# A change to a kernel

A Trainium2 kernel in raw Bass. Each change is traced through the code before it is run; then its result is given, and at the end why.

## The inputs

From the reference program:

~~~python
kernel_name = 'mk_decoder_postln_d1_seqx_r8_f287f1'
~~~

The reference program's inputs, by name, type and shape:

~~~text
x: float32 [32, 64, 128]
ctx_1024: float32 [32, 64, 128]
L0_attn_wq_sem: float32 [128, 64]
L0_attn_wk_sem: float32 [128, 64]
L0_attn_wq_geo: float32 [128, 64]
L0_attn_wk_geo: float32 [128, 64]
L0_attn_wv: float32 [128, 128]
L0_attn_wo: float32 [128, 128]
L0_attn_k_sem_null: float32 [64]
L0_attn_k_geo_null: float32 [64]
L0_attn_v_null: float32 [128]
L0_xattn_Wq: float32 [128, 128]
L0_xattn_bq: float32 [128]
L0_xattn_Wk: float32 [128, 128]
L0_xattn_bk: float32 [128]
L0_xattn_Wv: float32 [128, 128]
L0_xattn_bv: float32 [128]
L0_xattn_Wo: float32 [128, 128]
L0_xattn_bo: float32 [128]
L0_ffn_W1: float32 [8, 128, 512]
L0_ffn_b1: float32 [8, 512]
L0_ffn_W2: float32 [8, 512, 128]
L0_ffn_b2: float32 [8, 128]
L0_ffn_Wr: float32 [128, 8]
L0_ffn_br: float32 [8]
~~~

## The kernel

This version passes the check below. Parts that the changes do not touch are left out, as marked.

~~~python
from contextlib import ExitStack
import numpy as np
import concourse.bass as bass
from concourse import mybir
ALU = mybir.AluOpType
ACT = mybir.ActivationFunctionType
AX = mybir.AxisListType
F32 = mybir.dt.float32
BF16 = mybir.dt.bfloat16
I32 = mybir.dt.int32
U32 = mybir.dt.uint32
P = 128
B, T, D = 32, 64, 128
H, HD = 16, 8
E, F = 8, 512
NT = B * T // P
BPT = P // T
EPS = 1e-5
STRIPS, HPS = 4, 4
FC = F // P
SLOTS = (NT * P + E * (P - 1)) // P
PAD_ROWS = NT + 1
REGION = PAD_ROWS * P
ROW = D + 2
NO_TOKEN = 1 << 20
WROW = F + FC
SCALE = 0.5
RING = 6
PAIR = 2 * (HD + 1)
KW = T + 1
EXT = D + E
UCOLS = E + 2 * BPT * 4
CHUNK = 3
CONSTS = [("ident", 128), ("cos8", 8), ("sin4", 4), ("strip_head", 4), ("causal", T),
# ... lines 35 to 41 left out
NCONST = _at
FIRST_CONSTS, SECOND_CONSTS = COL["center"][0], COL["tap_of"][0]
def routed_at(t):
    return max(t + 2, 5 + t // 2)
# ... lines 46 to 54 left out
    def part(self, k):
        return slice(self.first + 2 * k, min(self.first + 2 * k + 2, self.first + self.size))
GROUPS = [Group(0, 0, 4), Group(1, 4, 4), Group(2, 8, 2), Group(3, 10, 2), Group(4, 12, 2), Group(5, 14, 2)]
for _g in GROUPS[1:]:
    _g.wide_before = GROUPS[_g.n - 1].wide_before + (GROUPS[_g.n - 1].parts > 1)
LAST = GROUPS[-1]
STEPS = LAST.mixed_at + LAST.more + 4
def due(step, lag):
    return [g for g in GROUPS if g.ready + lag == step]
def due_mixed(step, lag):
    return [g for g in GROUPS if g.mixed_at + g.more + lag == step]
def first_mixed_in(step):
    return [g for g in GROUPS if g.mixed_at == step]
def second_mixed_in(step):
    return [g for g in GROUPS if g.more and g.mixed_at + 1 == step]
def routed_in(step):
    return [t for t in range(NT) if routed_at(t) == step]
class Tile:
    def __init__(self, c, i=None, U=1):
        self.c, self.i, self.U = c, i, U
        self.n = c if i is None else i * U + c
    def __add__(self, k):
        return Tile(self.c + k, self.i, self.U)
    def ring(self, size):
        return self.c % size
    def turn(self, size):
        return self.c // size if self.i is None else self.i * (self.U // size) + self.c // size
def run_steps(eng, step, total, U, tail):
    looped = (total - tail) // U
    with eng.Fori(0, looped) as i:
        for c in range(U):
            step(Tile(c, i, U), False)
    for n in range(looped * U, total):
        step(Tile(n), True)
def decoder_layer(nc, a, out):
    with ExitStack() as ctx:
        def sb(name, shape, dt=F32):
            return ctx.enter_context(nc.sbuf_tensor(name, shape, dt))
        def sem(name):
            return ctx.enter_context(nc.semaphore(name))
        rows_dram = nc.dram_tensor("token_rows", (E * REGION + P, ROW), F32, kind="Internal").ap()
        ps = ctx.enter_context(nc.psum_tensor("ps", [P, 8, 512], F32))
# ... lines 97 to 103 left out
        vnull_bc, woT = sb("vnull_bc", [P, P]), sb("woT", [P, P])
# ... lines 105 to 110 left out
        def const(name, parts=P):
            lo, hi = COL[name]
            return consts[0:parts, lo:hi]
        ident = const("ident")
# ... lines 115 to 117 left out
        vnull = sb("vnull", [P, H * (HD + 1)])
        wvoT, wqc, bvo_col = sb("wvoT", [P, P]), sb("wqc", [P, P]), sb("bvo_col", [P, 1])
        wvo, bvo = sb("wvo", [P, EXT]), sb("bvo", [P, EXT])
        sk_taps = sb("sk_taps", [P, B, 8])
        x_route, a_route = sb("x_route", [P, NT, UCOLS]), sb("a_route", [P, NT, UCOLS])
        mean_bias = sb("mean_bias", [P, NT, 8])
        routed = sb("routed", [P, NT, UCOLS])
        xT = sb("xT", [P, NT, P])
        roped, rope_b = sb("roped", [P, 4, 256]), sb("rope_b", [P, 4, 128])
        qkT, k4 = sb("qkT", [P, 2, 2 * P]), sb("k4", [P, 2, BPT, HPS, KW])
        v_blocks = sb("v_blocks", [P, 4, BPT * 8 * PAIR])
        row_max = sb("row_max", [P, 2, H])
        probs, null_e = sb("probs", [P, 2, H * T + H]), sb("null_e", [P, 2, H])
        probsT = sb("probsT", [P, 2, 8, P])
        null_v = sb("null_v", [P, 2, H * (HD + 1)])
        rden, attn, attnT = sb("rden", [P, 2, H]), sb("attn", [P, 2, P]), sb("attnT", [P, NT, P])
        y_all = sb("y_all", [P, NT, D])
        x1, y2 = sb("x1", [P, NT, D + UCOLS]), sb("y2", [P, NT, EXT])
        stats, mv = sb("stats", [P, NT, 6]), sb("mv", [P, NT, 2])
        square_sum = sb("square_sum", [P, NT])
        var_eps, rstd, shift = sb("var_eps", [P, 2, NT]), sb("rstd", [P, 2, NT]), sb("shift", [P, NT])
        sumT, skT = sb("sumT", [P, B]), sb("skT", [P, B])
        w_max, w_rec, w_sum = sb("w_max", [P, NT]), sb("w_rec", [P, NT]), sb("w_sum", [P, NT])
        w_tok, w_taps = sb("w_tok", [P, NT, 8]), sb("w_taps", [P, 4, 8, 8])
# ... lines 142 to 151 left out
        e_f, e_i = sb("e_f", [P, SLOTS]), sb("e_i", [P, SLOTS], I32)
        gelu_first = sb("gelu_first", [P, 1])
        g_rows = sb("g_rows", [P, RING, ROW])
        z_token = sb("z_token", [P, RING, 1], I32)
        gxT, gelT = sb("gxT", [P, 2, P]), sb("gelT", [P, 2, F])
        z, z_stats, z_mv, z_rstd = sb("z", [P, 2, D]), sb("z_stats", [P, 2, 6]), sb("z_mv", [P, 2, 2]), sb("z_rstd", [P, 2, 2])
        z_out = sb("z_out", [P, RING, D])
        S = {name: sem(name) for name in """
            wqk_in consts_in center_in late_consts_in router_in weights_in wv_in cols_in vnull_in wo_in x_in0 x_in1 x_in2 x_in3 x_in4 x_in5 x_in6
            x_all_in ctxT_in ffn_in ids_in pads_made pads_in zero_made mask_ready blocks_clear blocks_zero knull_ready vnull_ready
            proj_done rope_b_done rope_done v_done qkT_ready k4_ready
            v_ready null_e_ready scored used0 used1 max_ready probsT_done probsT_ready null_v_ready attn_done attn_w attn_r
            attn_ready attnT_done attnT_ready wo_done wo_used stats_ready
            folds1_done folds1_ready folds2_done folds2_ready wvo_ready ctx_sums sk_done bq_ready sk_ready sk_taps_ready
            x_route_done x_route_ready a_route_done a_route_ready bias_done bias_ready
            cw_done cw_taken cw_ready ranks_in
            routed_done routed_ready agg_ready eps_ready rstd_ready shift_ready x1_ready scaled_ready
            mean_done m_max m_sub m_exp m_sum m_rec taps_ready perm_ready wnorm_ready circ_ready
            mix_a_done mix_b_done y2_a_ready y2_b_ready squared
            eps2_ready rstd2_ready x2_ready lg_ready lmax_ready ld_ready lex_ready
            lsum_ready gate_ready eqr_ready first_ready onehot_ready ranks_done counts_done ranks_taken
# ... lines 173 to 177 left out
        X_LOADS = [(0, 1), (1, 2), (2, 3), (3, 4), (4, 8), (8, 12), (12, 16)]
        x_in = [S[f"x_in{k}"] for k, (lo, hi) in enumerate(X_LOADS) for _ in range(lo, hi)]
        def count_first(eng, *values):
            values = [v if isinstance(v, int) else eng.to_reg(v) for v in values]
            eng.wait_ge(S["consts_in"], 16)
            return values if len(values) > 1 else values[0]
        class SlotValues:
            def __init__(self, eng, name, table, highest):
                self.eng, self.table, self.highest = eng, table, highest
                self.regs = [eng.alloc_register(f"{name}{r}") for r in range(RING)]
            def load(self, first, n=RING):
                regs = [self.regs[(first.c + k) % RING] for k in range(n)]
                self.eng.reg_load(regs, self.table[0:1, bass.ds(first.n, n)])
            def of(self, t):
                return nc.snap(self.regs[t.ring(RING)], min_val=0, max_val=self.highest)
        used = [S[f"used{half}"] for half in range(2)]
        gathered = [S[f"gathered{r}"] for r in range(RING)]
        stored = [S[f"out_st{r}"] for r in range(RING)]
        w1_in = [S[f"w1_in{r}"] for r in range(RING)]
        strips_ps = ps[:, 0:STRIPS, 0:HPS * KW].rearrange("p s (h k) -> p s h k", k=KW)
        turned_ps = ps[:, 4, :]
        wo_ps, routed_ps = ps[:, 5, 256:384], ps[:, 5, 384:512]
        attn_ps, free6 = ps[:, 6, 0:H * (HD + 1)], ps[:, 6, 144:512]
        qkT_ps, v_ps, attnT_ps = ps[:, 7, 0:256], ps[:, 7, 256:384], ps[:, 7, 384:512]
        counts_ps = ps[:, 2, 0:E]
        def proj_ps(t):
            return ps[:, {1: 6, 2: 4}.get(t, 5), 0:256]
        def alone(step):
            return step >= NT
        def late(g):
            return alone(g.ready + 1)
        def mean_ps(g):
            return ps[:, 0, 0:8 * g.size] if alone(g.ready + 1) else free6[:, 272:272 + 8 * g.size]
        def mix_ps(g, k):
            n = EXT * (g.part(k).stop - g.part(k).start)
            return ps[:, 1, 0:n] if alone(g.mixed_at) else free6[:, 0:n]
        def ranks_ps(g):
            return ps[:, 3, 0:E * g.size] if alone(g.mixed_at + g.more + 2) else free6[:, 304:304 + E * g.size]
        def scale_routed(eng, ops, g):
            eng.wait_ge(S["rstd_ready"], g.n + 1)
            eng.wait_ge(S["routed_ready"], g.ready - routed_at(0) + 1)
            ops.tensor_tensor(x1[:, g.span, D:], routed[:, g.span, :], rstd[:, 0, g.span].unsqueeze(2).to_broadcast([P, g.size, UCOLS]),
                              ALU.mult).then_inc(S["scaled_ready"], 1)
        def taps(eng, ops, g):
            eng.wait_ge(S["m_exp"], g.n + 1)
            shape = [P, g.size, 8, 8]
            ops.tensor_tensor(w_taps[:, 0:g.size, :, :], w_tok[:, g.span, :].unsqueeze(2).to_broadcast(shape),
                              const("tap_of").rearrange("p (r c) -> p r c", c=8).unsqueeze(1).to_broadcast(shape),
                              ALU.mult).then_inc(S["taps_ready"], 1)
        def circulants(eng, ops, g):
            eng.wait_ge(S["perm_ready"], g.n + 1)
            eng.wait_ge(S["m_rec"], g.n + 1)
            ops.tensor_tensor(w_norm[:, g.span, :], w_perm[:, g.span, :],
                              w_rec[:, g.span].unsqueeze(2).to_broadcast([P, g.size, 8]), ALU.mult).then_inc(S["wnorm_ready"], 1)
            eng.wait_ge(S["wnorm_ready"], g.n + 1)
            shape = [P, g.size, 16, 8]
            ops.tensor_tensor(circ[:, g.span, :].rearrange("p t (a r) -> p t a r", r=8),
                              const("band").rearrange("p (a r) -> p a r", r=8).unsqueeze(1).to_broadcast(shape),
                              w_norm[:, g.span, :].unsqueeze(2).to_broadcast(shape), ALU.mult).then_inc(S["circ_ready"], 1)
        block = ctx.enter_context(nc.Block())
        @block.sync
        def _(sp):
            def load_x(k):
                lo, hi = X_LOADS[k]
                sp.dma_start(xT[:, lo:hi, :], a["xT"][:, lo * P:hi * P].rearrange("d (t p) -> d t p", p=P)).then_inc(S[f"x_in{k}"], 16)
# ... lines 243 to 264 left out
            def fill_region(e):
                region = rows_dram[e * REGION:(e + 1) * REGION, :].rearrange("(p k) w -> p k w", k=PAD_ROWS)
                sp.dma_start(region, pad_rows[:, :, :]).then_inc(S["pads_in"], 16)
            sp.wait_ge(S["pads_made"], 2)
            sp.dma_start(rows_dram[E * REGION:, :], pad_rows[:, 0, :]).then_inc(S["pads_in"], 16)
            for e in range(E):
                fill_region(e)
            sp.dma_start(w2[:, :], a["w2"]).then_inc(S["ffn_in"], 16)
            sp.dma_start(b2_bc[:, :], a["b2"].partition_broadcast(P)).then_inc(S["ffn_in"], 16)
            slot_rows = SlotValues(sp, "row", row_at, E * REGION)
            slot_experts = SlotValues(sp, "w1_of", e_i, E - 1)
            def load_rows(t, static):
                r = t.ring(RING)
                if not static or t.c >= RING:
                    sp.wait_ge(S["token_taken"], t.n - (RING - 1))
                sp.dma_start(g_rows[:, r, :], rows_dram[bass.ds(slot_rows.of(t), P), :]).then_inc(gathered[r], 16)
            def load_w1(t, static):
                r = t.ring(RING)
                if not static or t.c >= RING:
                    sp.wait_ge(S["gel_ready"], (t.n - (RING - 1)) * 2)
                sp.dma_start(w1[:, r, :], a["w1"][bass.ds(slot_experts.of(t) * P, P), :]).then_inc(w1_in[r], 16)
# ... lines 286 to 305 left out
        def _(pool):
            def rope_add(t):
                pool.wait_ge(S["rope_b_done"], t + 1)
                r = t % 4
                ra = roped[:, r, :].rearrange("p (h c) -> p h c", c=HD)[:, :, 0:4]
                nc.gpsimd.tensor_tensor(ra, ra, rope_b[:, r, :].rearrange("p (h c) -> p h c", c=4), ALU.add).then_inc(S["rope_done"], 1)
            def k_blocks(t):
                pool.wait_ge(S["qkT_ready"], t + 1)
                r = t % 2
                src = qkT[:, r, P:2 * P].rearrange("p (b k) -> p b k", b=BPT).unsqueeze(2).to_broadcast([P, BPT, HPS, T])
                m = const("strip_head").unsqueeze(1).unsqueeze(3).to_broadcast([P, BPT, HPS, T])
                nc.gpsimd.tensor_tensor(k4[:, r, :, :, 0:T], src, m, ALU.mult).then_inc(S["k4_ready"], 1)
            def null_values(t):
                pool.wait_ge(S["null_e_ready"], t + 1)
                if t >= 2:
                    pool.wait_ge(S["attn_w"], t - 1)
                r = t % 2
                nc.gpsimd.tensor_tensor(null_v[:, r, :].rearrange("p (h w) -> p h w", w=HD + 1),
                                        null_e[:, r, :].unsqueeze(2).to_broadcast([P, H, HD + 1]),
                                        vnull[:, :].rearrange("p (h w) -> p h w", w=HD + 1), ALU.mult).then_inc(S["null_v_ready"], 1)
            def inverse_std(g):
                pool.wait_ge(S["eps_ready"], g.n + 1)
                nc.gpsimd.tensor_tensor(rstd[:, 0, g.span], var_eps[:, 0, g.span], const("minus_half")[:, g.span], ALU.pow).then_inc(S["rstd_ready"], 1)
            def second_inverse_std(g):
                pool.wait_ge(S["squared"], g.first + g.size)
                nc.gpsimd.tensor_scalar(var_eps[:, 1, g.span], square_sum[:, g.span], 1.0 / D, EPS, ALU.mult, ALU.add).then_inc(S["eps2_ready"], 1)
                pool.wait_ge(S["eps2_ready"], g.n + 1)
                nc.gpsimd.tensor_tensor(rstd[:, 1, g.span], var_eps[:, 1, g.span], const("minus_half")[:, g.span], ALU.pow).then_inc(S["rstd2_ready"], 1)
            def context_bias(c):
                pool.wait_ge(S["cw_taken"], c + 1)
                cw_c = cw[:, CHUNK * c:min(CHUNK * c + CHUNK, NT), :]
                nc.gpsimd.tensor_tensor(cw_c, cw_c, bvo[:, :].unsqueeze(1).to_broadcast(list(cw_c.shape)), ALU.add).then_inc(S["cw_ready"], 1)
            def scatter(g):
                pool.wait_ge(S["slots_ready"], g.n + 1)
                pool.wait_ge(S["gate_ready"], g.n + 1)
                pool.wait_ge(S["x2_ready"], g.first + g.size)
                for t in g.tiles:
                    pool.indirect_dma_start(out=rows_dram, out_offset=bass.IndirectOffsetOnAxis(ap=slots[:, t:t + 1], axis=0),
                                            in_=rows[:, t, :], in_offset=None, bounds_check=E * REGION - 1,
                                            oob_is_err=False).then_inc(S["scattered"], 16)
            nc.gpsimd.memset(pad_rows[:, :, 0:D + 1], 0.0).then_inc(S["pads_made"], 1)
            nc.gpsimd.memset(pad_rows[:, :, D + 1:D + 2].bitcast(I32), NO_TOKEN).then_inc(S["pads_made"], 1)
            rope_add(0)
            rope_add(1)
            pool.wait_ge(S["consts_in"], 16)
            k_blocks(0)
            rope_add(2)
            k_blocks(1)
            k_blocks(2)
            pool.wait_ge(S["vnull_ready"], 1)
            for t in range(STEPS):
                for g in due(t, 1):
                    inverse_std(g)
                for g in due_mixed(t, 1):
                    second_inverse_std(g)
                for g in due(t, 1):
                    if not late(g):
                        scale_routed(pool, nc.gpsimd, g)
                if t + 3 < NT:
                    rope_add(t + 3)
                if t < NT:
                    null_values(t)
                for g in due(t, 2):
                    if not late(g):
                        circulants(pool, nc.gpsimd, g)
                if due_mixed(t, 3) == GROUPS[0:1]:
                    pool.wait_ge(S["pads_in"], 16 * (E + 1))
                for g in due_mixed(t, 3):
                    scatter(g)
                if t + 3 < NT:
                    k_blocks(t + 3)
                if t == 2:
                    pool.wait_ge(S["wvo_ready"], 1)
                if 2 <= t and CHUNK * (t - 2) < NT:
                    context_bias(t - 2)
                if t == 3:
                    pool.wait_ge(S["late_consts_in"], 16)
                    pool.wait_ge(S["ids_in"], 16)
                    nc.gpsimd.tensor_copy(rows[:, :, D + 1:D + 2].bitcast(I32).squeeze(2), token_ids[:, :])
                for g in due(t, 1):
                    if not late(g):
                        taps(pool, nc.gpsimd, g)
            def deviation(t):
                r = t.ring(2)
                turn = count_first(pool, t.n + 1)
                pool.wait_ge(S["z_eps"], turn)
                nc.gpsimd.tensor_tensor(z_rstd[:, r, 1:2], z_rstd[:, r, 0:1], const("minus_half")[:, 0:1], ALU.pow).then_inc(S["z_rs"], 1)
            def store(t):
                q = t.ring(RING)
                turn = count_first(pool, t.n + 1)
                pool.wait_ge(S["z_ready"], turn)
                pool.indirect_dma_start(out=out, out_offset=bass.IndirectOffsetOnAxis(ap=z_token[:, q, :].bitcast(U32), axis=0),
                                        in_=z_out[:, q, :], in_offset=None, bounds_check=NT * P - 1,
                                        oob_is_err=False).then_inc(stored[q], 16)
            deviation(Tile(0))
            def finish_tile(t, static):
                deviation(t + 1)
                store(t)
            run_steps(pool, finish_tile, SLOTS - 1, RING, 0)
            store(Tile(SLOTS - 1))
            for r in range(RING):
                pool.wait_ge(stored[r], 16 * ((SLOTS - 1 - r) // RING + 1))
        @block.tensor
        def _(pe):
            def project(t):
                pe.wait_ge(x_in[t], 16)
                if t >= 3:
                    pe.wait_ge(S["rope_b_done"], t)
                if t >= 7:
                    pe.wait_ge(S["wo_used"], t - 6)
                nc.tensor.matmul(proj_ps(t), xT[:, t, :], wqk[:, :], start=True, stop=True).then_inc(S["proj_done"], 1)
            def turn_qk(t):
                r = t % 4
                pe.wait_ge(S["rope_done"], t + 1)
                if t >= 1:
                    pe.wait_ge(S["v_ready"], t)
                if t >= 5:
                    pe.wait_ge(S["attnT_ready"], t - 4)
                nc.tensor.transpose(qkT_ps[:, 0:128], roped[:, r, 0:128], ident)
                nc.tensor.transpose(qkT_ps[:, 128:256], roped[:, r, 128:256], ident)
                for b in range(BPT):
                    for half in range(2):
                        heads = wv[:, :].rearrange("d (g two w) -> d two g w", two=2, w=HD)[:, half, :, :]
                        last = nc.tensor.matmul(v_ps[64 * half:64 * half + 64, b * T:(b + 1) * T], xT[:, t, b * T:(b + 1) * T],
                                                heads, start=True, stop=True)
                last.then_inc(S["v_done"], 1)
            def scores(t):
                r = t % 2
                if t >= 1:
                    pe.wait_ge(used[0], t)
                    pe.wait_ge(used[1], t)
                for s in range(STRIPS):
                    for b in range(BPT):
                        k = b if s < 2 else 1 - b
                        rows_k = slice(64 * k, 64 * k + 64)
                        nc.tensor.matmul(ps[b * T:(b + 1) * T, s, 0:HPS * KW], ident_b[rows_k, rows_k],
                                         causal_b[rows_k, :].unsqueeze(1).to_broadcast([T, HPS, KW]),
                                         start=True, stop=False, skip_group_check=True)
                pe.wait_ge(S["k4_ready"], t + 1)
                for s in range(STRIPS):
                    rows_s = slice(32 * s, 32 * s + 32)
                    for b in range(BPT):
                        last = nc.tensor.matmul(ps[b * T:(b + 1) * T, s, 0:HPS * KW], qkT[rows_s, r, b * T:(b + 1) * T],
                                                k4[rows_s, r, b, :, :].rearrange("p h k -> p (h k)"),
                                                start=False, stop=True, skip_group_check=True)
                last.then_inc(S["scored"], 1)
            def turn_probs(t, half):
                r = t % 2
                pe.wait_ge(used[half], t + 1)
                if t + half >= 1:
                    pe.wait_ge(S["probsT_ready"], t * 2 + half)
                for c in range(4 * half, 4 * half + 4):
                    last = nc.tensor.transpose(turned_ps[:, (c % 4) * P:(c % 4 + 1) * P], probs[:, r, c * P:(c + 1) * P], ident)
                last.then_inc(S["probsT_done"], 1)
            def mix_values(t):
                r = t % 2
                pe.wait_ge(S["probsT_ready"], t * 2 + 2)
                pe.wait_ge(S["v_ready"], t + 1)
                for c in range(8):
                    for b in range(BPT):
                        at = PAIR * (8 * b + c)
                        last = nc.tensor.matmul(ps[b * T:(b + 1) * T, 6, PAIR * c:PAIR * (c + 1)], probsT[:, r, c, b * T:(b + 1) * T],
                                                v_blocks[:, t % 4, at:at + PAIR], start=True, stop=True)
                last.then_inc(S["attn_done"], 1)
            def turn_attn(t):
                pe.wait_ge(S["attn_ready"], t + 1)
                pe.wait_ge(S["v_ready"], min(t + 5, NT))
                if t >= 1:
                    pe.wait_ge(S["attnT_ready"], t)
                nc.tensor.transpose(attnT_ps, attn[:, t % 2, :], ident).then_inc(S["attnT_done"], 1)
            def project_out(t):
                pe.wait_ge(S["attnT_ready"], t + 1)
                if t >= 1:
                    pe.wait_ge(S["wo_used"], t)
                pe.wait_ge(S["rope_b_done"], min(t + 6, NT))
                nc.tensor.matmul(wo_ps, attnT[:, t, :], wo[:, :], start=True, stop=True).then_inc(S["wo_done"], 1)
            def weight_folds():
                pe.wait_ge(S["weights_in"], 48)
                pe.wait_ge(S["center_in"], 16)
                pe.wait_ge(S["cols_in"], 16)
                nc.tensor.matmul(free6[:, 0:128], xattn_w[:, 3, :], xattn_w[:, 2, :], start=True, stop=True)
                nc.tensor.matmul(free6[:, 128:256], xattn_w[:, 0, :], const("center"), start=True, stop=True)
                nc.tensor.matmul(free6[:, 256:257], xattn_w[:, 3, :], cols[:, 3:4], start=True, stop=True)
                nc.tensor.matmul(free6[:, 264:264 + E], const("center"), wr[:, :], start=True, stop=True).then_inc(S["folds1_done"], 1)
            def centered_folds():
                center_wr = consts[:, COL["center"][0]:COL["wr_room"][1]]
                pe.wait_ge(S["folds1_ready"], 4)
                nc.tensor.matmul(free6[:, 0:EXT], wvoT[:, :], center_wr, start=True, stop=True)
                nc.tensor.matmul(free6[:, EXT:2 * EXT], bvo_col[:, 0:1].to_broadcast([P, P]), center_wr, start=True, stop=True)
                nc.tensor.matmul(free6[:, 2 * EXT:2 * EXT + E], woT[:, :], const("wr_room"), start=True, stop=True).then_inc(S["folds2_done"], 1)
            def context_keys():
                pe.wait_ge(S["ctx_sums"], 4)
                pe.wait_ge(S["folds2_ready"], 2)
                nc.tensor.matmul(free6[:, 0:B], xattn_w[:, 1, :], sumT[:, :], start=True, stop=True).then_inc(S["sk_done"], 1)
            def route_of_x():
                pe.wait_ge(S["sk_taps_ready"], 1)
                nc.tensor.matmul(free6[:, 0:256], wqc[:, :], sk_taps[:, :, :].rearrange("p b c -> p (b c)"), start=True, stop=True).then_inc(S["x_route_done"], 1)
            def route_of_attn():
                pe.wait_ge(S["x_route_ready"], 1)
                nc.tensor.matmul(free6[:, 0:256], woT[:, :], x_route[:, :, E:], start=True, stop=True).then_inc(S["a_route_done"], 1)
# ... lines 506 to 512 left out
            def context(c, t):
                pe.wait_ge(S["ctxT_in"], 16)
                pe.wait_ge(S["wvo_ready"], 1)
                pe.wait_ge(S["probsT_ready"], 2 * t)
                for k, i in enumerate(range(CHUNK * c, min(CHUNK * c + CHUNK, NT))):
                    last = nc.tensor.matmul(turned_ps[:, k * EXT:(k + 1) * EXT], ctxT[:, i * P:(i + 1) * P], wvo[:, :], start=True, stop=True)
                last.then_inc(S["cw_done"], 1)
# ... lines 520 to 590 left out
            turn_qk(0)
            project(2)
            pe.wait_ge(S["mask_ready"], 1)
            pe.wait_ge(S["knull_ready"], 1)
            scores(0)
            turn_qk(1)
            project(3)
            turn_qk(2)
            for t in range(STEPS):
                if 2 <= t < NT + 2:
                    turn_attn(t - 2)
                if 2 <= t and CHUNK * (t - 2) < NT:
                    context(t - 2, t)
                if t + 1 < NT:
                    scores(t + 1)
                if t == 0:
                    pe.wait_ge(S["rope_b_done"], 3)
                if t <= NT:
                    sixth_bank_read(t - 1)
# ... lines 610 to 649 left out
            def gxT_ps(r):
                return ps[:, 4 + r, 0:P]
            def y_ps(r):
                return ps[:, 6 + r, 0:D]
            def hT_ps(r, c):
                return ps[:, 2 * r + c // 2, (c % 2) * P:(c % 2 + 1) * P]
            def turn_rows(t):
                pe.wait_ge(gathered[t.ring(RING)], (t.turn(RING) + 1) * 16)
                nc.tensor.transpose(gxT_ps(t.ring(2)), g_rows[:, t.ring(RING), 0:D], ident).then_inc(S["gxT_done"], 1)
# ... lines 659 to 689 left out
            def expert_step(t, static):
                if not static or t.c + 1 < SLOTS:
                    up(t + 1)
                if not static or t.c + 3 < SLOTS:
                    turn_rows(t + 3)
                down(t, static)
# ... lines 696 to 707 left out
        def _(act):
            def copy(o, i):
                return nc.scalar.activation(o, i, ACT.Copy)
            act.wait_ge(S["zero_made"], 1)
            nc.scalar.activation(exp_first[:, :], zero_col[:, :], ACT.Exp)
            def take_probsT(t, half):
                act.wait_ge(S["probsT_done"], t * 2 + 1 + half)
                nc.scalar.activation(probsT[:, t % 2, 4 * half:4 * half + 4, :].rearrange("p a b -> p (a b)"), turned_ps,
                                     ACT.Exp, scale=SCALE).then_inc(S["probsT_ready"], 1)
            def take_attnT(t):
                act.wait_ge(S["attnT_done"], t + 1)
                copy(attnT[:, t, :], attnT_ps).then_inc(S["attnT_ready"], 1)
            def take_qv(t):
                act.wait_ge(S["v_done"], t + 1)
                copy(qkT[:, t % 2, :], qkT_ps).then_inc(S["qkT_ready"], 1)
                for half in range(2):
                    rows_h = slice(64 * half, 64 * half + 64)
                    dst = v_blocks[rows_h, t % 4, :].rearrange("p (g w) -> p g w", w=PAIR)
                    src = v_ps[rows_h, :].rearrange("p (g w) -> p g w", w=HD)
                    last = copy(dst[:, :, half * (HD + 1):half * (HD + 1) + HD], src)
                last.then_inc(S["v_ready"], 1)
            def null_weights(t):
                act.wait_ge(used[1], t + 1)
                if t >= 2:
                    act.wait_ge(S["null_v_ready"], t - 1)
                nc.scalar.activation(null_e[:, t % 2, :], probs[:, t % 2, H * T:H * T + H], ACT.Exp, scale=SCALE).then_inc(S["null_e_ready"], 1)
            def take_context(c):
                act.wait_ge(S["cw_done"], c + 1)
                tiles = slice(CHUNK * c, min(CHUNK * c + CHUNK, NT))
                n = EXT * (tiles.stop - tiles.start)
                copy(cw[:, tiles, :].rearrange("p a b -> p (a b)"), turned_ps[:, 0:n]).then_inc(S["cw_taken"], 1)
            def first_norm(g):
                act.wait_ge(S["shift_ready"], g.n + 1)
                for t in g.tiles:
                    nc.scalar.activation(x1[:, t, 0:D], y_all[:, t, :], ACT.Identity, scale=rstd[:, 0, t:t + 1],
                                         bias=shift[:, t:t + 1]).then_inc(S["x1_ready"], 1)
            def square_sums(g, k, ready, count):
                act.wait_ge(S[ready], count)
                for t in range(g.part(k).start, g.part(k).stop):
                    nc.scalar.activation(rows[:, t, 0:D], y2[:, t, 0:D], ACT.Square, accum_out=square_sum[:, t:t + 1]).then_inc(S["squared"], 1)
            def second_norm(g):
                act.wait_ge(S["rstd2_ready"], g.n + 1)
                for t in g.tiles:
                    nc.scalar.activation(rows[:, t, 0:D], y2[:, t, 0:D], ACT.Identity, scale=rstd[:, 1, t:t + 1]).then_inc(S["x2_ready"], 1)
            def exp_means(g):
                act.wait_ge(S["m_sub"], g.n + 1)
                nc.scalar.activation(w_tok[:, g.span, :], w_tok[:, g.span, :], ACT.Exp).then_inc(S["m_exp"], 1)
            def exp_logits(g):
                act.wait_ge(S["ld_ready"], g.n + 1)
                nc.scalar.activation(lex[:, g.span, :], lg[:, g.span, :], ACT.Exp).then_inc(S["lex_ready"], 1)
            act.wait_ge(S["blocks_zero"], 1)
            take_qv(0)
            take_qv(1)
            null_weights(0)
            take_qv(2)
            for t in range(STEPS):
                if 2 <= t < NT + 2:
                    take_attnT(t - 2)
                for g in due_mixed(t, 2):
                    exp_logits(g)
                    if g is LAST:
                        nc.scalar.activation(gelu_first[:, :], zero_col[:, :], ACT.Gelu)
                for g in due(t, 2):
                    first_norm(g)
                for g in due_mixed(t, 1):
                    second_norm(g)
                if 2 <= t and CHUNK * (t - 2) < NT:
                    take_context(t - 2)
                if t < NT:
                    take_probsT(t, 0)
                if t + 3 < NT:
                    take_qv(t + 3)
                if t < NT:
                    take_probsT(t, 1)
                if t + 1 < NT:
                    null_weights(t + 1)
                for g in due(t, 1):
                    exp_means(g)
                for g in first_mixed_in(t):
                    square_sums(g, 0, "y2_a_ready", g.n + 1)
                for g in second_mixed_in(t):
                    square_sums(g, 1, "y2_b_ready", g.wide_before + 1)
            act.wait_ge(S["e_ready"], 1)
            slot_experts = SlotValues(act, "first_w1_of", e_i, E - 1)
            slot_experts.load(Tile(0))
            def load_w1(t):
                act.dma_start(w1[:, t.c, :], a["w1"][bass.ds(slot_experts.of(t) * P, P), :]).then_inc(w1_in[t.c], 16)
            for n in range(RING):
                load_w1(Tile(n))
            def take_rows(t):
                act.wait_ge(S["gxT_done"], t.n + 1)
                copy(gxT[:, t.ring(2), :], ps[:, 4 + t.ring(2), 0:P]).then_inc(S["gxT_ready"], 1)
            def gelu(t):
                r, q = t.ring(2), t.ring(RING)
                for c in range(FC):
                    if c % 2 == 0:
                        act.wait_ge(S["up_done"], t.n * 2 + 1 + c // 2)
                    last = nc.scalar.activation(gelT[:, r, c * P:(c + 1) * P], ps[:, 2 * r + c // 2, (c % 2) * P:(c % 2 + 1) * P],
                                                ACT.Gelu, bias=w1[:, q, F + c:F + c + 1])
# ... lines 807 to 812 left out
            def expert_step(t, static):
                if not static or t.c + 1 < SLOTS:
                    gelu(t + 1)
                if not static or t.c + 3 < SLOTS:
                    take_rows(t + 3)
            run_steps(act, expert_step, SLOTS, RING, 3)
        @block.vector
        def _(dve):
            v = nc.vector
            route_step = [0]
            def chained(ins, name="route"):
                route_step[0] += 1
                ins.then_inc(S["route"], 1)
                dve.wait_ge(S["route"], route_step[0])
# ... lines 827 to 832 left out
                v.tensor_tensor(ra, main, const("cos8").unsqueeze(1).to_broadcast([P, 2 * H, HD]), ALU.mult)
                for a in (0, 2):
                    last = v.tensor_tensor(rb[:, :, a:a + 2], main[:, :, 2 - a:4 - a],
                                           const("sin4")[:, a:a + 2].unsqueeze(1).to_broadcast([P, 2 * H, 2]), ALU.mult)
                last.then_inc(S["rope_b_done"], 1)
            def subtract_max(t):
                r = t % 2
                dve.wait_ge(S["scored"], t + 1)
                v.tensor_reduce(row_max[:, r, :].rearrange("p (s h) -> p s h", h=HPS), strips_ps, AX.X, ALU.max).then_inc(S["max_ready"], 1)
                if t >= 2:
                    dve.wait_ge(S["null_e_ready"], t - 1)
                dve.wait_ge(S["max_ready"], t + 1)
                for half in range(2):
                    if half == 1:
                        v.tensor_tensor(probs[:, r, H * T:H * T + H].rearrange("p (s h) -> p s h", h=HPS), strips_ps[:, :, :, T],
                                        row_max[:, r, :].rearrange("p (s h) -> p s h", h=HPS), ALU.subtract)
                    top = row_max[:, r, 8 * half:8 * half + 8].rearrange("p (s h) -> p s h", h=HPS)
                    v.tensor_tensor(probs[:, r, 512 * half:512 * half + 512].rearrange("p (s h k) -> p s h k", h=HPS, k=T),
                                    strips_ps[:, 2 * half:2 * half + 2, :, 0:T], top.unsqueeze(3).to_broadcast([P, 2, HPS, T]),
                                    ALU.subtract).then_inc(used[half], 1)
            def normalize(t):
                r = t % 2
                heads = attn_ps.rearrange("p (h w) -> p h w", w=HD + 1)
                dve.wait_ge(S["attn_done"], t + 1)
                dve.wait_ge(S["null_v_ready"], t + 1)
                v.tensor_tensor(attn_ps, attn_ps, null_v[:, r, :], ALU.add).then_inc(S["attn_w"], 1)
                dve.wait_ge(S["attn_w"], t + 1)
                v.reciprocal(rden[:, r, :], heads[:, :, HD]).then_inc(S["attn_r"], 1)
                dve.wait_ge(S["attn_r"], t + 1)
                v.tensor_tensor(attn[:, r, :].rearrange("p (h w) -> p h w", w=HD), heads[:, :, 0:HD],
                                rden[:, r, :].unsqueeze(2).to_broadcast([P, H, HD]), ALU.mult).then_inc(S["attn_ready"], 1)
            def residual(t):
                dve.wait_ge(S["wo_done"], t + 1)
                dve.wait_ge(S["proj_done"], min(t + 7, NT))
                v.tensor_tensor(y_all[:, t, :], wo_ps, x_all[:, t, :], ALU.add).then_inc(S["wo_used"], 1)
                dve.wait_ge(S["wo_used"], t + 1)
                v.bn_stats(stats[:, t, :], y_all[:, t, :]).then_inc(S["stats_ready"], 1)
            v.memset(zero_col[:, :], 0.0).then_inc(S["zero_made"], 1)
            v.memset(v_blocks[:, :, :], 0.0).then_inc(S["blocks_clear"], 1)
            dve.wait_ge(S["blocks_clear"], 1)
            for half in range(2):
                ones_at = v_blocks[64 * half:64 * half + 64, :, :].rearrange("p r (g w) -> p (r g) w", w=PAIR)[:, :, half * (HD + 1) + HD]
                last = v.memset(ones_at, 1.0)
            last.then_inc(S["blocks_zero"], 1)
            dve.wait_ge(S["consts_in"], 16)
            rope(0)
            v.tensor_copy(ident_b, ident)
            v.memset(causal_b[:, T:KW], 0.0)
            v.tensor_copy(causal_b[:, 0:T], const("causal")).then_inc(S["mask_ready"], 1)
            rope(1)
            dve.wait_ge(S["cols_in"], 16)
            v.tensor_scalar(k4[:, :, :, :, T].rearrange("p r b h -> p (r b) h"), const("strip_head").unsqueeze(1).to_broadcast([P, 2 * BPT, HPS]),
                            cols[:, 0:1], None, ALU.mult).then_inc(S["knull_ready"], 1)
            rope(2)
            vnull_h = vnull[:, :].rearrange("p (h w) -> p h w", w=HD + 1)
            v.memset(vnull_h[:, :, HD], 1.0)
            dve.wait_ge(S["vnull_in"], 16)
            v.tensor_copy(vnull_h[:, :, 0:HD], vnull_bc[:, :].rearrange("p (h w) -> p h w", w=HD)).then_inc(S["vnull_ready"], 1)
            subtract_max(0)
            def weight_folds():
                dve.wait_ge(S["folds1_done"], 1)
                dve.wait_ge(S["cols_in"], 16)
                v.tensor_copy(wvoT[:, :], free6[:, 0:128]).then_inc(S["folds1_ready"], 1)
                v.tensor_copy(wqc[:, :], free6[:, 128:256]).then_inc(S["folds1_ready"], 1)
                v.tensor_tensor(bvo_col[:, :], free6[:, 256:257], cols[:, 4:5], ALU.add).then_inc(S["folds1_ready"], 1)
                v.tensor_copy(const("wr_room"), free6[:, 264:264 + E]).then_inc(S["folds1_ready"], 1)
            def centered_folds():
                dve.wait_ge(S["folds2_done"], 1)
                dve.wait_ge(S["folds1_ready"], 4)
                v.tensor_copy(wvo[:, :], free6[:, 0:EXT])
                v.tensor_copy(bvo[:, :], free6[:, EXT:2 * EXT]).then_inc(S["wvo_ready"], 1)
                v.tensor_copy(a_route[:, :, 0:E], free6[:, 2 * EXT:2 * EXT + E].unsqueeze(1).to_broadcast([P, NT, E])).then_inc(S["folds2_ready"], 1)
                v.tensor_copy(x_route[:, :, 0:E], const("wr_room").unsqueeze(1).to_broadcast([P, NT, E])).then_inc(S["folds2_ready"], 1)
            def context_sums(c):
                span = slice(c * B // 4, (c + 1) * B // 4)
                dve.wait_ge(S["ctxT_in"], 16)
                v.tensor_reduce(sumT[:, span], ctxT[:, :].rearrange("p (b k) -> p b k", k=T)[:, span, :], AX.X, ALU.add).then_inc(S["ctx_sums"], 1)
            def context_keys():
                v.tensor_scalar(cols[:, 1:3], cols[:, 1:3], float(T), None, ALU.mult).then_inc(S["bq_ready"], 1)
                dve.wait_ge(S["bq_ready"], 1)
                dve.wait_ge(S["sk_done"], 1)
                v.tensor_scalar(skT[:, :], free6[:, 0:B], cols[:, 2:3], 1.0 / (H * T), ALU.add, ALU.mult).then_inc(S["sk_ready"], 1)
                dve.wait_ge(S["sk_ready"], 1)
                v.tensor_tensor(sk_taps[:, :, :], skT[:, :].unsqueeze(2).to_broadcast([P, B, 8]),
                                const("chan8").unsqueeze(1).to_broadcast([P, B, 8]), ALU.mult).then_inc(S["sk_taps_ready"], 1)
            def route_of_x():
                dve.wait_ge(S["x_route_done"], 1)
                v.tensor_copy(x_route[:, :, E:], free6[:, 0:256].rearrange("p (t c) -> p t c", c=16)).then_inc(S["x_route_ready"], 1)
            def route_of_attn():
                dve.wait_ge(S["a_route_done"], 1)
                v.tensor_copy(a_route[:, :, E:], free6[:, 0:256].rearrange("p (t c) -> p t c", c=16)).then_inc(S["a_route_ready"], 1)
            def query_bias():
                dve.wait_ge(S["bias_done"], 1)
                v.tensor_copy(mean_bias[:, :, :], free6[:, 0:128].rearrange("p (t c) -> p t c", c=8)).then_inc(S["bias_ready"], 1)
            def take_routed(t):
                tiles = routed_in(t)
                v.tensor_copy(routed[:, tiles[0]:tiles[-1] + 1, :], routed_ps[:, 0:UCOLS * len(tiles)].rearrange("p (t c) -> p t c", c=UCOLS)).then_inc(S["routed_ready"], 1)
            def variance(g):
                dve.wait_ge(S["stats_ready"], g.first + g.size)
                for t in g.tiles:
                    v.bn_aggr(mv[:, t, :], stats[:, t, :]).then_inc(S["agg_ready"], 1)
                dve.wait_ge(S["agg_ready"], g.first + g.size)
                v.tensor_scalar(var_eps[:, 0, g.span], mv[:, g.span, 1], EPS, None, ALU.add).then_inc(S["eps_ready"], 1)
            def shifts(g):
                dve.wait_ge(S["rstd_ready"], g.n + 1)
                v.scalar_tensor_tensor(shift[:, g.span], mv[:, g.span, 0], -1.0, rstd[:, 0, g.span], ALU.mult, ALU.mult).then_inc(S["shift_ready"], 1)
            def subtract_mean_max(g):
                dve.wait_ge(S["mean_done"], g.n + 1)
# ... lines 941 to 945 left out
            def weight_sums(g):
                dve.wait_ge(S["m_exp"], g.n + 1)
                v.tensor_reduce(w_sum[:, g.span], w_tok[:, g.span, :], AX.X, ALU.add).then_inc(S["m_sum"], 1)
                dve.wait_ge(S["m_sum"], g.n + 1)
                v.reciprocal(w_rec[:, g.span], w_sum[:, g.span]).then_inc(S["m_rec"], 1)
            def permute(g):
                dve.wait_ge(S["taps_ready"], g.n + 1)
                v.tensor_reduce(w_perm[:, g.span, :], w_taps[:, 0:g.size, :, :], AX.X, ALU.add).then_inc(S["perm_ready"], 1)
# ... lines 954 to 976 left out
            def gates(g):
                dve.wait_ge(S["lex_ready"], g.n + 1)
                v.tensor_reduce(lsum[:, g.span], lex[:, g.span, :], AX.X, ALU.add).then_inc(S["lsum_ready"], 1)
                dve.wait_ge(S["lsum_ready"], g.n + 1)
                v.reciprocal(rows[:, g.span, D:D + 1].squeeze(2), lsum[:, g.span]).then_inc(S["gate_ready"], 1)
            def place(g):
                dve.wait_ge(S["ranks_done"], g.n + 1)
                v.tensor_tensor(slot_f[:, g.span, :], ranks_ps(g).rearrange("p (t e) -> p t e", e=E), onehot[:, g.span, :], ALU.mult).then_inc(S["ranks_taken"], 1)
                dve.wait_ge(S["ranks_taken"], g.n + 1)
                v.tensor_reduce(slots[:, g.span], slot_f[:, g.span, :], AX.X, ALU.max).then_inc(S["slots_ready"], 1)
# ... lines 987 to 1101 left out
            def finish(t):
                r, q = t.ring(2), t.ring(RING)
                dve.wait_ge(S["z_rs"], t.n + 1)
                v.tensor_scalar(z_out[:, q, :], z[:, r, :], z_mv[:, r, 0:1], z_rstd[:, r, 1:2], ALU.subtract, ALU.mult).then_inc(S["z_ready"], 1)
# ... lines 1106 to 1121 left out
            def expert_step(t, static):
                combine(t, static)
                z_statistics(t, static)
# ... lines 1125 to 1162 left out
def kernel(**inputs):
# ... lines 1164 to 1167 left out
    L = "L0_attn_"
    def headed(geo, sem):
        return np.concatenate([geo.reshape(-1, H, 4), sem.reshape(-1, H, 4)], 2).reshape(-1, P)
    f32, ids = shape_constants()
    A = "L0_xattn_"
    M = "L0_ffn_"
# ... lines 1174 to 1188 left out
    aps = {k: nc.dram_tensor("in_" + k, v.shape, mybir.dt.from_np(v.dtype), kind="ExternalInput").ap() for k, v in arrays.items()}
    out = nc.dram_tensor("out_0", (B * T, D), F32, kind="ExternalOutput").ap()
# ... lines 1191 to 1194 left out
~~~

## The check

Each version is built for the chip and then run in the instruction-level simulator with its race detector on. The run must end, and the outputs must be finite and agree with the reference within bounds. A version can fail by a data race, a semaphore race, a deadlock, NaN or inf, wrong values, a read of memory that it has not written, or a refusal by the build. The simulator fills memory that was never written with NaN and refuses most reads of bytes that still belong to an earlier tile.

## Change 1, to the kernel above

~~~diff
--- before.py
+++ after.py
@@ -127,9 +127,9 @@
         qkT, k4 = sb("qkT", [P, 2, 2 * P]), sb("k4", [P, 2, BPT, HPS, KW])
         v_blocks = sb("v_blocks", [P, 4, BPT * 8 * PAIR])
         row_max = sb("row_max", [P, 2, H])
-        probs, null_e = sb("probs", [P, 2, H * T + H]), sb("null_e", [P, 2, H])
+        probs, null_eT = sb("probs", [P, 2, H * T + H]), sb("null_eT", [H, 2, P])
         probsT = sb("probsT", [P, 2, 8, P])
-        null_v = sb("null_v", [P, 2, H * (HD + 1)])
+        null_rows = sb("null_rows", [H, H * (HD + 1)])
         rden, attn, attnT = sb("rden", [P, 2, H]), sb("attn", [P, 2, P]), sb("attnT", [P, NT, P])
         y_all = sb("y_all", [P, NT, D])
         x1, y2 = sb("x1", [P, NT, D + UCOLS]), sb("y2", [P, NT, EXT])
@@ -158,9 +158,9 @@
         z_out = sb("z_out", [P, RING, D])
         S = {name: sem(name) for name in """
             wqk_in consts_in center_in late_consts_in router_in weights_in wv_in cols_in vnull_in wo_in x_in0 x_in1 x_in2 x_in3 x_in4 x_in5 x_in6
-            x_all_in ctxT_in ffn_in ids_in pads_made pads_in zero_made mask_ready blocks_clear blocks_zero knull_ready vnull_ready
+            x_all_in ctxT_in ffn_in ids_in pads_made pads_in zero_made mask_ready blocks_clear blocks_zero knull_ready vnull_made vnull_ready
             proj_done rope_b_done rope_done v_done qkT_ready k4_ready
-            v_ready null_e_ready scored used0 used1 max_ready probsT_done probsT_ready null_v_ready attn_done attn_w attn_r
+            v_ready null_e_ready scored used0 used1 max_ready probsT_done probsT_ready null_turned attn_done attn_r
             attn_ready attnT_done attnT_ready wo_done wo_used stats_ready
             folds1_done folds1_ready folds2_done folds2_ready wvo_ready ctx_sums sk_done bq_ready sk_ready sk_taps_ready
             x_route_done x_route_ready a_route_done a_route_ready bias_done bias_ready
@@ -196,6 +196,7 @@
         w1_in = [S[f"w1_in{r}"] for r in range(RING)]
         strips_ps = ps[:, 0:STRIPS, 0:HPS * KW].rearrange("p s (h k) -> p s h k", k=KW)
         turned_ps = ps[:, 4, :]
+        nullT_ps = ps[0:H, 0, 384:512]
         wo_ps, routed_ps = ps[:, 5, 256:384], ps[:, 5, 384:512]
         attn_ps, free6 = ps[:, 6, 0:H * (HD + 1)], ps[:, 6, 144:512]
         qkT_ps, v_ps, attnT_ps = ps[:, 7, 0:256], ps[:, 7, 256:384], ps[:, 7, 384:512]
@@ -315,14 +316,6 @@
                 src = qkT[:, r, P:2 * P].rearrange("p (b k) -> p b k", b=BPT).unsqueeze(2).to_broadcast([P, BPT, HPS, T])
                 m = const("strip_head").unsqueeze(1).unsqueeze(3).to_broadcast([P, BPT, HPS, T])
                 nc.gpsimd.tensor_tensor(k4[:, r, :, :, 0:T], src, m, ALU.mult).then_inc(S["k4_ready"], 1)
-            def null_values(t):
-                pool.wait_ge(S["null_e_ready"], t + 1)
-                if t >= 2:
-                    pool.wait_ge(S["attn_w"], t - 1)
-                r = t % 2
-                nc.gpsimd.tensor_tensor(null_v[:, r, :].rearrange("p (h w) -> p h w", w=HD + 1),
-                                        null_e[:, r, :].unsqueeze(2).to_broadcast([P, H, HD + 1]),
-                                        vnull[:, :].rearrange("p (h w) -> p h w", w=HD + 1), ALU.mult).then_inc(S["null_v_ready"], 1)
             def inverse_std(g):
                 pool.wait_ge(S["eps_ready"], g.n + 1)
                 nc.gpsimd.tensor_tensor(rstd[:, 0, g.span], var_eps[:, 0, g.span], const("minus_half")[:, g.span], ALU.pow).then_inc(S["rstd_ready"], 1)
@@ -352,7 +345,6 @@
             rope_add(2)
             k_blocks(1)
             k_blocks(2)
-            pool.wait_ge(S["vnull_ready"], 1)
             for t in range(STEPS):
                 for g in due(t, 1):
                     inverse_std(g)
@@ -363,8 +355,6 @@
                         scale_routed(pool, nc.gpsimd, g)
                 if t + 3 < NT:
                     rope_add(t + 3)
-                if t < NT:
-                    null_values(t)
                 for g in due(t, 2):
                     if not late(g):
                         circulants(pool, nc.gpsimd, g)
@@ -434,6 +424,7 @@
                 if t >= 1:
                     pe.wait_ge(used[0], t)
                     pe.wait_ge(used[1], t)
+                    pe.wait_ge(S["null_e_ready"], t)
                 for s in range(STRIPS):
                     for b in range(BPT):
                         k = b if s < 2 else 1 - b
@@ -454,18 +445,23 @@
                 pe.wait_ge(used[half], t + 1)
                 if t + half >= 1:
                     pe.wait_ge(S["probsT_ready"], t * 2 + half)
+                if half == 1:
+                    nc.tensor.transpose(nullT_ps, probs[:, r, H * T:H * T + H], ident).then_inc(S["null_turned"], 1)
                 for c in range(4 * half, 4 * half + 4):
                     last = nc.tensor.transpose(turned_ps[:, (c % 4) * P:(c % 4 + 1) * P], probs[:, r, c * P:(c + 1) * P], ident)
                 last.then_inc(S["probsT_done"], 1)
             def mix_values(t):
                 r = t % 2
+                pe.wait_ge(S["null_e_ready"], t + 1)
+                pe.wait_ge(S["vnull_ready"], 1)
+                nc.tensor.matmul(attn_ps, null_eT[:, r, :], null_rows[:, :], start=True, stop=False, skip_group_check=True)
                 pe.wait_ge(S["probsT_ready"], t * 2 + 2)
                 pe.wait_ge(S["v_ready"], t + 1)
                 for c in range(8):
                     for b in range(BPT):
                         at = PAIR * (8 * b + c)
                         last = nc.tensor.matmul(ps[b * T:(b + 1) * T, 6, PAIR * c:PAIR * (c + 1)], probsT[:, r, c, b * T:(b + 1) * T],
-                                                v_blocks[:, t % 4, at:at + PAIR], start=True, stop=True)
+                                                v_blocks[:, t % 4, at:at + PAIR], start=False, stop=True, skip_group_check=True)
                 last.then_inc(S["attn_done"], 1)
             def turn_attn(t):
                 pe.wait_ge(S["attn_ready"], t + 1)
@@ -727,10 +723,8 @@
                     last = copy(dst[:, :, half * (HD + 1):half * (HD + 1) + HD], src)
                 last.then_inc(S["v_ready"], 1)
             def null_weights(t):
-                act.wait_ge(used[1], t + 1)
-                if t >= 2:
-                    act.wait_ge(S["null_v_ready"], t - 1)
-                nc.scalar.activation(null_e[:, t % 2, :], probs[:, t % 2, H * T:H * T + H], ACT.Exp, scale=SCALE).then_inc(S["null_e_ready"], 1)
+                act.wait_ge(S["null_turned"], t + 1)
+                nc.scalar.activation(null_eT[:, t % 2, :], nullT_ps, ACT.Exp, scale=SCALE).then_inc(S["null_e_ready"], 1)
             def take_context(c):
                 act.wait_ge(S["cw_done"], c + 1)
                 tiles = slice(CHUNK * c, min(CHUNK * c + CHUNK, NT))
@@ -758,7 +752,6 @@
             act.wait_ge(S["blocks_zero"], 1)
             take_qv(0)
             take_qv(1)
-            null_weights(0)
             take_qv(2)
             for t in range(STEPS):
                 if 2 <= t < NT + 2:
@@ -778,9 +771,8 @@
                 if t + 3 < NT:
                     take_qv(t + 3)
                 if t < NT:
+                    null_weights(t)
                     take_probsT(t, 1)
-                if t + 1 < NT:
-                    null_weights(t + 1)
                 for g in due(t, 1):
                     exp_means(g)
                 for g in first_mixed_in(t):
@@ -839,8 +831,6 @@
                 r = t % 2
                 dve.wait_ge(S["scored"], t + 1)
                 v.tensor_reduce(row_max[:, r, :].rearrange("p (s h) -> p s h", h=HPS), strips_ps, AX.X, ALU.max).then_inc(S["max_ready"], 1)
-                if t >= 2:
-                    dve.wait_ge(S["null_e_ready"], t - 1)
                 dve.wait_ge(S["max_ready"], t + 1)
                 for half in range(2):
                     if half == 1:
@@ -854,9 +844,6 @@
                 r = t % 2
                 heads = attn_ps.rearrange("p (h w) -> p h w", w=HD + 1)
                 dve.wait_ge(S["attn_done"], t + 1)
-                dve.wait_ge(S["null_v_ready"], t + 1)
-                v.tensor_tensor(attn_ps, attn_ps, null_v[:, r, :], ALU.add).then_inc(S["attn_w"], 1)
-                dve.wait_ge(S["attn_w"], t + 1)
                 v.reciprocal(rden[:, r, :], heads[:, :, HD]).then_inc(S["attn_r"], 1)
                 dve.wait_ge(S["attn_r"], t + 1)
                 v.tensor_tensor(attn[:, r, :].rearrange("p (h w) -> p h w", w=HD), heads[:, :, 0:HD],
@@ -887,7 +874,10 @@
             vnull_h = vnull[:, :].rearrange("p (h w) -> p h w", w=HD + 1)
             v.memset(vnull_h[:, :, HD], 1.0)
             dve.wait_ge(S["vnull_in"], 16)
-            v.tensor_copy(vnull_h[:, :, 0:HD], vnull_bc[:, :].rearrange("p (h w) -> p h w", w=HD)).then_inc(S["vnull_ready"], 1)
+            v.tensor_copy(vnull_h[:, :, 0:HD], vnull_bc[:, :].rearrange("p (h w) -> p h w", w=HD)).then_inc(S["vnull_made"], 1)
+            dve.wait_ge(S["vnull_made"], 1)
+            v.tensor_tensor(null_rows[:, :].rearrange("p (h w) -> p h w", w=HD + 1), vnull_h[0:H, :, :],
+                            ident[0:H, 0:H].unsqueeze(2).to_broadcast([H, H, HD + 1]), ALU.mult).then_inc(S["vnull_ready"], 1)
             subtract_max(0)
             def weight_folds():
                 dve.wait_ge(S["folds1_done"], 1)
~~~

### Trace

1. The hunks in order.
 - Buffers: `null_e` becomes `null_eT` [16, 2, 128]; `null_v` becomes `null_rows` [16, 144].
 - Semaphores: `null_v_ready` and `attn_w` go; `null_turned` and `vnull_made` come.
 - `nullT_ps` is new: partitions 0-15, bank 0, columns 384:512.
 - Pool: `null_values`, its `vnull_ready` wait and its call are removed.
 - PE `scores`: a wait on `null_e_ready` at `t` for t >= 1.
 - PE `turn_probs`: for half 1, a transpose into `nullT_ps` that increments `null_turned`.
 - PE `mix_values`: an opening matmul over `attn_ps` with start=True; the 16 small matmuls become start=False.
 - ACT `null_weights`: waits on `null_turned`, reads PSUM, writes `null_eT`; its prologue call goes, and the loop call moves to before `take_probsT(t, 1)`.
 - DVE `subtract_max`: one wait removed. `normalize`: the null add and its two waits removed.
 - DVE prologue: `vnull_made`, then `null_rows` is built as vnull times the 16x16 identity.

2. Are the new operands legal? The transpose reads `probs[:, r, 1024:1040]`, [128, 16] fp32, and writes [16, 128] fp32 in one bank, 512 bytes per partition. The opening matmul has K=16, M=128, N=144; both operands start at partition 0, and the output is 576 bytes in bank 6. The `null_rows` multiply reads partitions 0-15 of two SBUF tensors that both start in quadrant 0. The ACT activation reads PSUM and writes SBUF. All are allowed. SBUF use: the old pair took 2*16*4 + 2*144*4 = 1280 bytes per partition, the new pair 2*128*4 + 144*4 = 1600. That is 320 bytes of growth, so no full sum is needed. The semaphore count is unchanged, two out and two in.

3. Is `null_rows` written before its first read? The DVE copy of vnull increments `vnull_made`, the DVE waits for 1, and the multiply increments `vnull_ready`. `ident` was awaited earlier by `dve.wait_ge(S["consts_in"], 16)`. The ones column is memset by an earlier DVE instruction, ahead of the copy in the strict FIFO queue. In `mix_values`, PE waits for `vnull_ready` 1. Row h holds vnull only in head h's nine columns, so `null_eT.T @ null_rows` gives e_h * vnull_h. The algebra is right.

4. Does the accumulation in bank 6 hold? The start=True matmul writes all 128 partitions of columns 0:144, clears the bank's bits in four quadrants and sets the bits on those columns. The later matmuls write 64-partition halves of 18 columns, 8*18 = 144, and so add everywhere. The clear touches bits only, so completed data in `free6` stays. A group left open in `free6` across this matmul would be harmed. The old start=True matmuls cleared the same bank, 64 partitions at a time, so that exposure is not new. The code of `sixth_bank_read` and `sixth_bank_written` is left out, so their handover is not judged further.

5. Can bank 0 collide? The transpose into `nullT_ps` follows `pe.wait_ge(used[half], t + 1)` with half=1, and the last DVE read of the strips for tile t raised that count. ACT then reads bank 0, quadrant 0. A `scores` for the next tile would write the same bank and quadrant, and the new wait is meant to hold it back. What matters is where that wait sits in PE's program.

6. Which value does it demand on the first trip? In `scores(t)` the line is `pe.wait_ge(S["null_e_ready"], t)`. For `scores(0)` the `if t >= 1` skips it. For `scores(1)` it demands 1. The loop of PE runs, at t=0: `if 2 <= t < NT + 2: turn_attn(t - 2)`, skipped; the context call, skipped; then `if t + 1 < NT: scores(t + 1)`, which is `scores(1)`. So at the first loop step PE stands at `null_e_ready >= 1`.

7. Who raises `null_e_ready` to 1? The increment is on the activation in `null_weights(0)`, whose first line is `act.wait_ge(S["null_turned"], t + 1)`, needing 1. `null_turned` is incremented only in `turn_probs(t, 1)`, on PE. Has PE issued `turn_probs(0, 1)` before `scores(1)`? The printed stretch after the omitted lines 520 to 590 is `turn_qk(0)`, `project(2)`, two waits, `scores(0)`, `turn_qk(1)`, `project(3)`, `turn_qk(2)`, then the loop. No `turn_probs` stands there, and none of those printed bodies calls it.

8. Could an omitted line hold that call before `turn_qk(0)`? `turn_probs(0, 1)` waits for `used[1] >= 1`. That comes from `subtract_max(0)`, which waits for `scored >= 1`, raised by `scores(0)`, which PE issues later. A call placed there would itself never finish. So `turn_probs(0, 1)` can only come after `scores(1)`, in the lines left out later in the step.

9. Is ACT stuck as well? Its loop at t=0 goes first to `take_probsT(0, 0)`, waiting for `probsT_done >= 1`, which also comes from `turn_probs(0, 0)`. That call is likewise behind `scores(1)` on PE by the argument of step 8. ACT never reaches `null_weights(0)`. Before the change, ACT ran `null_weights(0)` in its prologue on `used[1] >= 1`, and `scores(1)` waited only for `used[0]` and `used[1]` at 1, both raised by `subtract_max(0)`. The cycle is therefore new.

10. The same shape on a middle trip, t=7: `scores(8)` demands `null_e_ready >= 8`, whose eighth increment needs `null_turned` 8 from `turn_probs(7, 1)`, while PE is still at the head of step 7. On the last, t=14, `scores(15)` demands 15 and needs `turn_probs(14, 1)`. The wait is one tile ahead of what the pipeline order can supply, on every trip.

11. Remaining places: the removed `null_e_ready` wait in `subtract_max` protected the null columns of `probs`. Their reader is now the PE transpose, issued before the half-1 transposes, with `scores(t+2)` behind it and `scored` gating the DVE rewrite. `rden` and `attn` keep their order through `attn_r`. In the prologue, no new access precedes PE's stop except the DVE's `null_rows` build, closed in step 3.

12. Weighing: the prologue should run cleanly, `scores(0)` and `subtract_max(0)` complete, and then PE waits for `null_e_ready` 1 while ACT waits for `probsT_done` 1, whose only source is later in PE's own stream. This holds on every schedule and is met before the new transpose or accumulation runs. The expected result is a deadlock at the first loop step.

Verdict before the run: it deadlocks (chance of passing: 2 in 100).

### Result

The version deadlocked.

~~~text
DeadlockException: Deadlock detected!
simulate(): machine quiescent with 61 timeline(s) still parked — deadlock:
  core 0 I-2799: parked on SemWait { wait: SyncWait { sync_type: semaphore, id: 142, ant_name: Some("probsT_done"), wait_mode: sem_ge_imm, wait_value: Some(1), wait_reg: None }, receive_overhead_ns: 8 }
  core 0 I-3331: parked on SemWait { wait: SyncWait { sync_type: semaphore, id: 138, ant_name: Some("scored"), wait_mode: sem_ge_imm, wait_value: Some(2), wait_reg: None }, receive_overhead_ns: 7 }
[cut]
~~~

## Trying a fix

Steps 6 to 9 found it. I-2799's `probsT_done` at 1 fits ACT's `take_probsT(0, 0)`; I-3331's `scored` at 2 fits DVE's `subtract_max(1)`. The printed message is cut before any PE line. Both the null transpose and its activation must move ahead of that cycle.

~~~diff
--- before.py
+++ after.py
@@ -441,4 +441,7 @@
                                                 start=False, stop=True, skip_group_check=True)
                 last.then_inc(S["scored"], 1)
+            def turn_null(t):
+                pe.wait_ge(used[1], t + 1)
+                nc.tensor.transpose(nullT_ps, probs[:, t % 2, H * T:H * T + H], ident).then_inc(S["null_turned"], 1)
             def turn_probs(t, half):
                 r = t % 2
@@ -446,6 +449,4 @@
                 if t + half >= 1:
                     pe.wait_ge(S["probsT_ready"], t * 2 + half)
-                if half == 1:
-                    nc.tensor.transpose(nullT_ps, probs[:, r, H * T:H * T + H], ident).then_inc(S["null_turned"], 1)
                 for c in range(4 * half, 4 * half + 4):
                     last = nc.tensor.transpose(turned_ps[:, (c % 4) * P:(c % 4 + 1) * P], probs[:, r, c * P:(c + 1) * P], ident)
@@ -598,4 +599,6 @@
                 if 2 <= t and CHUNK * (t - 2) < NT:
                     context(t - 2, t)
+                if t < NT:
+                    turn_null(t)
                 if t + 1 < NT:
                     scores(t + 1)
@@ -757,4 +760,6 @@
                 if 2 <= t < NT + 2:
                     take_attnT(t - 2)
+                if t < NT:
+                    null_weights(t)
                 for g in due_mixed(t, 2):
                     exp_logits(g)
@@ -772,5 +777,4 @@
                     take_qv(t + 3)
                 if t < NT:
-                    null_weights(t)
                     take_probsT(t, 1)
                 for g in due(t, 1):
~~~

`turn_null(t)` needs only `used[1]` at `t + 1`, and ACT answers before `take_probsT(t, 0)`, so `scores(t + 1)` can pass its wait; the loop also covers tile 15. The new risk is that `scores(t + 1)` now waits for ACT to finish step `t - 1`, including `exp_means` and `square_sums`, whose left-out suppliers likely belong to that earlier step. The untested accumulation in bank 6 could hide a second fault. A pass is more likely than not. Chance of passing: 77 in 100.

The patched version passed the check.

The pass confirms that the cycle is broken and that the opening matmul in bank 6 agrees with the reference; the patched version was not run on a chip. It cures the fault and keeps `null_e_ready` in `scores`, giving up overlap: `scores(t + 1)` now follows ACT's step `t - 1`. "must move ahead" is too strong: with `nullT_ps` in a bank that `scores` does not write, so not in banks 0 to 3, and suitably guarded, that wait could go. The forecast guessed at left-out suppliers.

## Why change 1 failed

The rule comes from the code: a wait cannot precede, in its own stream, the instruction that feeds it, whether directly or through another engine. Before the change `null_weights(0)` read SBUF in ACT's prologue, and `scores(1)` waited only for `used` and, before its second group of matmuls, for `k4_ready` 2, which Pool raises in its prologue. A chip would hang too: the Trainium skill's page "Debugging Trainium Hangs" names an unsatisfiable set of semaphore waits as a cause of hangs.

The trace in hindsight. Steps 6 to 8 decided it and hold. One detail of step 9 is false: before the change `scores(1)` did not wait only for `used[0]` and `used[1]`, since its body also waits for `k4_ready` 2. Pool raises that in its prologue from `take_qv(1)`, so the conclusion that the cycle is new stands. The recount agrees: 1280 against 1600 bytes, 320 of growth, two semaphores out and two in, and demands of 1, 8 and 15 for `scores(1)`, `scores(8)` and `scores(15)`. Step 9 assumed that no group is due at step 0, since the `ready` values are left out; the parked wait on `probsT_done` 1 supports it. Step 4 left the hidden sixth-bank handover open. The deadlock does not settle that, but the patched version passes with the same opening matmul in bank 6.

To carry over. When a producer moves behind an instruction of the waiting engine itself, run that engine's first loop trip and check that every instruction of that engine on which a new wait's source depends stands earlier in its stream, with the software pipeline's one-tile lead counted.
